# Issue order of the self-attention score, probability and mix steps in a hand-synchronised decoder kernel

A Trainium2 kernel in raw Bass, reviewed for correctness before it was run.

## The reference

~~~python
import numpy as np
import jax
import jax.numpy as jnp
def _softmax(x, axis=-1):
    return jax.nn.softmax(x, axis=axis)
def _gelu(x):
    return jax.nn.gelu(x, approximate=True)
def _silu(x):
    return jax.nn.silu(x)
def _sigmoid(x):
    return jax.nn.sigmoid(x)
def _layernorm(x, axis=-1, eps=1e-05):
    m = jnp.mean(x, axis=axis, keepdims=True)
    v = jnp.var(x, axis=axis, keepdims=True)
    return (x - m) / jnp.sqrt(v + eps)
def _scatter_add(tgt, idx, src, axis=0):
    return tgt.at[idx].add(src)
def _segment_sum(src, seg, n):
    return jax.ops.segment_sum(src, seg, n)
kernel_name = 'mk_decoder_preln_d1_seqx_r2_4d025f'
def setup_inputs(seed: int=0):
    np.random.seed(seed)
    _w = jnp.asarray
    def _rec_inputs():
        import jax
        import jax.numpy as jnp
        _rk = jax.random.key(seed)
        x = 0.0002417 + 0.9998 * jax.random.normal(jax.random.fold_in(_rk, 1), (32, 224, 512), jnp.float32)
        _lenS = 224 - jax.random.randint(jax.random.fold_in(_rk, 7), (32,), 0, max(1, 224 // 4) + 1, jnp.int32)
        _lenS2 = 750 - jax.random.randint(jax.random.fold_in(_rk, 8), (32,), 0, max(1, 750 // 4) + 1, jnp.int32)
        _ctx_1024P = jax.random.normal(jax.random.fold_in(_rk, 11), (32, 16, 512), jnp.float32)
        _ctx_1024c = jax.random.dirichlet(jax.random.fold_in(_rk, 511), 0.3 * jnp.ones((16,), jnp.float32), (32, 750))
        _ctx_1024t = jnp.einsum('bsk,bkd->bsd', _ctx_1024c, _ctx_1024P)
        _ctx_1024t = _ctx_1024t * jax.lax.rsqrt(jnp.mean(jnp.square(_ctx_1024t)) + 1e-12) * 0.953939
        ctx_1024 = 7.22013e-05 + 1.00017 * (_ctx_1024t + 0.3 * jax.random.normal(jax.random.fold_in(_rk, 611), (32, 750, 512), jnp.float32))
        return (x, ctx_1024)
    x, ctx_1024 = _rec_inputs()
    def _L0_attn_setup():
        import jax, jax.numpy as jnp
        import numpy as np
        NUM_HEADS = 16
        key = jax.random.key(seed)
        ks = jax.random.split(key, 6)
        B, S, D = (2, 1024, 512)
        x = jax.random.normal(ks[0], (B, S, D), dtype=jnp.float32)
        s = 1.0 / np.sqrt(D)
        Wq = jax.random.normal(ks[1], (D, D), dtype=jnp.float32) * s
        Wk = jax.random.normal(ks[2], (D, D), dtype=jnp.float32) * s
        Wv = jax.random.normal(ks[3], (D, D), dtype=jnp.float32) * s
        Wff = jax.random.normal(ks[4], (D, D), dtype=jnp.float32) * s
        bff = jax.random.normal(ks[5], (D,), dtype=jnp.float32) * 0.01
        return {'x': x, 'Wq': Wq, 'Wk': Wk, 'Wv': Wv, 'Wff': Wff, 'bff': bff}
    _L0_attn_all = _L0_attn_setup()
    _L0_attn_in = {k: v for k, v in _L0_attn_all.items() if k in ('Wq', 'Wk', 'Wv', 'Wff', 'bff')}
    del _L0_attn_all
    def _L0_xattn_setup():
        import jax, jax.numpy as jnp
        import numpy as np
        D_MODEL = 512
        B, S = (4, 1024)
        key = jax.random.key(seed)
        ks = jax.random.split(key, 10)
        s = 1.0 / np.sqrt(D_MODEL)
        return {'k': jax.random.normal(ks[0], (B, S, D_MODEL), jnp.float32), 'v': jax.random.normal(ks[1], (B, S, D_MODEL), jnp.float32), 'q': jax.random.normal(ks[2], (B, S, D_MODEL), jnp.float32), 'Wk': jax.random.normal(ks[3], (D_MODEL, D_MODEL), jnp.float32) * s, 'Wv': jax.random.normal(ks[4], (D_MODEL, D_MODEL), jnp.float32) * s, 'bv': jnp.zeros((D_MODEL,), jnp.float32), 'Wq': jax.random.normal(ks[5], (D_MODEL, D_MODEL), jnp.float32) * s, 'bq': jnp.zeros((D_MODEL,), jnp.float32), 'Wo': jax.random.normal(ks[6], (D_MODEL, D_MODEL), jnp.float32) * s, 'bo': jnp.zeros((D_MODEL,), jnp.float32)}
    _L0_xattn_all = _L0_xattn_setup()
    _L0_xattn_in = {k: v for k, v in _L0_xattn_all.items() if k in ('Wk', 'Wv', 'bv', 'Wq', 'bq', 'Wo', 'bo')}
    del _L0_xattn_all
    def _L0_ffn_setup():
        import math
        import jax, jax.numpy as jnp
        import numpy as np
        B, S, H, BOT, RD, N, K = (4, 1024, 512, 128, 48, 2048, 8)
        key = jax.random.key(seed)
        ks = jax.random.split(key, 12)
        hidden_states = jax.random.normal(ks[0], (B, S, H), jnp.float32)
        q_proj_w = jax.random.normal(ks[1], (BOT, H), jnp.float32) * (1.0 / math.sqrt(H))
        router_w = jax.random.normal(ks[2], (RD, BOT), jnp.float32) * (1.0 / math.sqrt(BOT))
        aux_keys = jax.random.normal(ks[3], (N, BOT), jnp.float32) * 0.01
        aux_values = jax.random.normal(ks[4], (N, H), jnp.float32) * 0.02
        reliability_mask = jax.random.uniform(ks[5], (N,), jnp.float32)
        unc_w1 = jax.random.normal(ks[6], (H // 4, H), jnp.float32) * (1.0 / math.sqrt(H))
        unc_b1 = jnp.zeros((H // 4,), jnp.float32)
        unc_w2 = jax.random.normal(ks[7], (1, H // 4), jnp.float32) * 0.02
        unc_b2 = jnp.zeros((1,), jnp.float32)
        gate_w1 = jnp.asarray(0.5, jnp.float32)
        gate_bias = jnp.asarray(-1.0, jnp.float32)
        return {'hidden_states': hidden_states, 'q_proj_w': q_proj_w, 'router_w': router_w, 'aux_keys': aux_keys, 'aux_values': aux_values, 'reliability_mask': reliability_mask, 'unc_w1': unc_w1, 'unc_b1': unc_b1, 'unc_w2': unc_w2, 'unc_b2': unc_b2, 'gate_w1': gate_w1, 'gate_bias': gate_bias}
    _L0_ffn_all = _L0_ffn_setup()
    _L0_ffn_in = {k: v for k, v in _L0_ffn_all.items() if k in ('q_proj_w', 'router_w', 'aux_keys', 'aux_values', 'reliability_mask', 'unc_w1', 'unc_b1', 'unc_w2', 'unc_b2', 'gate_w1', 'gate_bias')}
    del _L0_ffn_all
    return {'x': x, 'ctx_1024': ctx_1024, 'L0_attn_Wq': _L0_attn_in['Wq'], 'L0_attn_Wk': _L0_attn_in['Wk'], 'L0_attn_Wv': _L0_attn_in['Wv'], 'L0_attn_Wff': _L0_attn_in['Wff'], 'L0_attn_bff': _L0_attn_in['bff'], 'L0_xattn_Wk': _L0_xattn_in['Wk'], 'L0_xattn_Wv': _L0_xattn_in['Wv'], 'L0_xattn_bv': _L0_xattn_in['bv'], 'L0_xattn_Wq': _L0_xattn_in['Wq'], 'L0_xattn_bq': _L0_xattn_in['bq'], 'L0_xattn_Wo': _L0_xattn_in['Wo'], 'L0_xattn_bo': _L0_xattn_in['bo'], 'L0_ffn_q_proj_w': _L0_ffn_in['q_proj_w'], 'L0_ffn_router_w': _L0_ffn_in['router_w'], 'L0_ffn_aux_keys': _L0_ffn_in['aux_keys'], 'L0_ffn_aux_values': _L0_ffn_in['aux_values'], 'L0_ffn_reliability_mask': _L0_ffn_in['reliability_mask'], 'L0_ffn_unc_w1': _L0_ffn_in['unc_w1'], 'L0_ffn_unc_b1': _L0_ffn_in['unc_b1'], 'L0_ffn_unc_w2': _L0_ffn_in['unc_w2'], 'L0_ffn_unc_b2': _L0_ffn_in['unc_b2'], 'L0_ffn_gate_w1': _L0_ffn_in['gate_w1'], 'L0_ffn_gate_bias': _L0_ffn_in['gate_bias']}
def reference(x, ctx_1024, L0_attn_Wq, L0_attn_Wk, L0_attn_Wv, L0_attn_Wff, L0_attn_bff, L0_xattn_Wk, L0_xattn_Wv, L0_xattn_bv, L0_xattn_Wq, L0_xattn_bq, L0_xattn_Wo, L0_xattn_bo, L0_ffn_q_proj_w, L0_ffn_router_w, L0_ffn_aux_keys, L0_ffn_aux_values, L0_ffn_reliability_mask, L0_ffn_unc_w1, L0_ffn_unc_b1, L0_ffn_unc_w2, L0_ffn_unc_b2, L0_ffn_gate_w1, L0_ffn_gate_bias):
    import jax
    import jax.numpy as jnp
    def _L0_attn_ref(x, Wq, Wk, Wv, Wff, bff):
        import jax, jax.numpy as jnp
        import numpy as np
        NUM_HEADS = 16
        B, S, D = x.shape
        H = NUM_HEADS
        Dh = D // H
        q = x @ Wq.T * (1.0 / jnp.sqrt(jnp.asarray(D, x.dtype)))
        k = x @ Wk.T
        v = x @ Wv.T
        q = q.reshape(B, S, H, Dh)
        k = k.reshape(B, S, H, Dh)
        v = v.reshape(B, S, H, Dh)
        scores = jnp.einsum('bqhd,bkhd->bhqk', q, k)
        attn = jax.nn.softmax(scores, axis=-1)
        out = jnp.einsum('bhqk,bkhd->bqhd', attn, v).reshape(B, S, D)
        return out @ Wff.T + bff
    def _L0_xattn_ref(k, v, q, Wk, Wv, bv, Wq, bq, Wo, bo):
        import jax, jax.numpy as jnp
        import numpy as np
        D_MODEL = 512
        B, S = (4, 1024)
        kp = jnp.einsum('bsd,ed->bse', k, Wk)
        vp = jnp.einsum('bsd,ed->bse', v, Wv) + bv
        qp = jnp.einsum('bsd,ed->bse', q, Wq) + bq
        scale = 1.0 / jnp.sqrt(jnp.float32(kp.shape[-1]))
        scores = jnp.einsum('bqd,bkd->bqk', qp, kp) * scale
        probs = jax.nn.softmax(scores, axis=-1)
        ctx = jnp.einsum('bqk,bkd->bqd', probs, vp)
        return jnp.einsum('bqd,ed->bqe', ctx, Wo) + bo
    def _L0_ffn_ref(hidden_states, q_proj_w, router_w, aux_keys, aux_values, reliability_mask, unc_w1, unc_b1, unc_w2, unc_b2, gate_w1, gate_bias):
        import math
        import jax, jax.numpy as jnp
        import numpy as np
        B, S, H, BOT, RD, N, K = (4, 1024, 512, 128, 48, 2048, 8)
        query = jnp.einsum('bsh,dh->bsd', hidden_states, q_proj_w)
        rq = jnp.einsum('bsd,rd->bsr', query, router_w)
        rk = jnp.einsum('nd,rd->nr', aux_keys, router_w)
        scores = jnp.einsum('bsr,nr->bsn', rq, rk) / math.sqrt(RD)
        scores = scores + reliability_mask[None, None, :]
        top_scores, top_idx = jax.lax.top_k(scores, K)
        mean = hidden_states.mean(axis=-1, keepdims=True)
        variance = ((hidden_states - mean) ** 2).mean(axis=-1)
        log_var = jnp.log1p(variance)
        normalized_var = log_var / (log_var.mean() + 1e-06)
        h1 = jax.nn.gelu(jnp.einsum('bsh,fh->bsf', hidden_states, unc_w1) + unc_b1, approximate=False)
        learned = (jnp.einsum('bsf,of->bso', h1, unc_w2) + unc_b2)[..., 0]
        uncertainty = jnp.clip(normalized_var * 0.5 + jax.nn.sigmoid(learned) * 2.5, 0.0, 5.0)
        gate = jax.nn.sigmoid(gate_w1 * uncertainty + gate_bias)
        w = jax.nn.softmax(top_scores, axis=-1)
        v = aux_values[top_idx]
        agg = jnp.einsum('bsk,bskh->bsh', w, v)
        out = hidden_states + gate[..., None] * agg
        return out
    x = x + _L0_attn_ref(_layernorm(x, axis=-1), L0_attn_Wq, L0_attn_Wk, L0_attn_Wv, L0_attn_Wff, L0_attn_bff)
    x = x + _L0_xattn_ref(ctx_1024, ctx_1024, _layernorm(x, axis=-1), L0_xattn_Wk, L0_xattn_Wv, L0_xattn_bv, L0_xattn_Wq, L0_xattn_bq, L0_xattn_Wo, L0_xattn_bo)
    x = x + _L0_ffn_ref(_layernorm(x, axis=-1), L0_ffn_q_proj_w, L0_ffn_router_w, L0_ffn_aux_keys, L0_ffn_aux_values, L0_ffn_reliability_mask, L0_ffn_unc_w1, L0_ffn_unc_b1, L0_ffn_unc_w2, L0_ffn_unc_b2, L0_ffn_gate_w1, L0_ffn_gate_bias)
    return x
_drawn_inputs = setup_inputs
def setup_inputs(seed=0):
    import zlib
    import numpy as np
    out = dict(_drawn_inputs(seed))
    spreads = {'L0_xattn_bv': (0.0, 0.1),
     'L0_xattn_bq': (0.0, 0.45),
     'L0_xattn_bo': (0.0, 0.1),
     'L0_ffn_unc_b1': (0.0, 0.8)}
    factors = {'L0_attn_Wq': 3.088,
     'L0_attn_Wk': 3.016,
     'L0_attn_bff': 6.089,
     'L0_ffn_q_proj_w': 8.0,
     'L0_ffn_router_w': 8.0,
     'L0_ffn_aux_keys': 8.0,
     'L0_ffn_aux_values': 8.0,
     'L0_ffn_unc_w1': 8.0,
     'L0_ffn_unc_w2': 8.0}
    for name, (base, spread) in spreads.items():
        noise = np.random.default_rng([zlib.crc32(name.encode()), seed]).standard_normal(out[name].shape)
        drawn = base * np.exp(spread * noise) if base else spread * noise
        out[name] = jnp.asarray(drawn.astype(out[name].dtype))
    for name, factor in factors.items():
        out[name] = (out[name] * factor).astype(out[name].dtype)
    return out
~~~

## The kernel before

This version deadlocked:

~~~text
DeadlockException: Deadlock detected!
simulate(): machine quiescent with 57 timeline(s) still parked — deadlock:
  core 0 I-1953: parked on SemWait { wait: SyncWait { sync_type: semaphore, id: 100, ant_name: Some("A_full0"), wait_mode: sem_ge_imm, wait_value: Some(5), wait_reg: None }, receive_overhead_ns: 7 }
  core 0 I-1955: parked on DeviceAcquire { device: Engine { engine: DVE, component: WAIT_STAGE }, role: OTHER, parts: DeviceParts { mask: 65535, mode: 0 } }
  core 0 I-1956: parked on DeviceAcquire { device: Engine { engine: DVE, component: WAIT_STAGE }, role: OTHER, parts: DeviceParts { mask: 65535, mode: 0 } }
  core 0 I-1957: parked on DeviceAcquire { device: Engine { engine: DVE, component: WAIT_STAGE }, role: OTHER, parts: DeviceParts { mask: 65535, mode: 0 } }
  core 0 I-1958: parked on DeviceAcquire { device: Engine { engine: DVE, component: WAIT_STAGE }, role: OTHER, parts: DeviceParts { mask: 65535, mode: 0 } }
  core 0 I-1959: parked on DeviceAcquire { device: Engine { engine: DVE, component: WAIT_STAGE }, role: OTHER, parts: DeviceParts { mask: 65535, mode: 0 } }
  core 0 I-1961: parked on DeviceAcquire { device: Engine { engine: DVE, component: WAIT_STAGE }, role: OTHER, parts: DeviceParts { mask: 65535, mode: 0 } }
  core 0 I-1963: parked on DeviceAcquire { device: Engine { engine: DVE, component: WAIT_STAGE }, role: OTHER, parts: DeviceParts { mask: 65535, mode: 0 } }
[cut]
~~~

Parts that the change does not touch are left out, as marked.

~~~python
from contextlib import ExitStack
import concourse.bass as bass
from concourse import mybir
F32 = mybir.dt.float32
F32R = mybir.dt.float32r
I32 = mybir.dt.int32
U32 = mybir.dt.uint32
ALL = slice(None)
ALU = mybir.AluOpType
ACT = mybir.ActivationFunctionType
AX_X = mybir.AxisListType.X
AX_XY = mybir.AxisListType.XY
P = 128
B, S, D = 32, 224, 512
C = D // P
T, R = 2, S // 2
H = 16
DH = D // H
HB = P // DH
NB = H // HB
UNITS = NB * T
SK = 750
KC = 6
KP = SK // KC
HK = SK // 2
N, K8, RD = 2048, 8, 48
BOT = 128
LO = 64
RS = LO + RD
KG = 2
PARTS = K8 // KG
CHUNKS = T * PARTS
BANK = 512
EPS = 1e-5
RSQRT_SEED = 1597463007.0
BANKS = {"A": 4, "X": 2, "F": 2}
ORDER = (
    ("X", "norm", 0), ("X", "ctx", 0), ("X", "ctx", 1), ("X", "turn", 0), ("F", "norm", 0),
    ("X", "query", 0), ("F", "turn", 0), ("A", "norm", 0), ("F", "route", 0), ("G", "sum", 0), ("G", "sum", 1),
    ("A", "turn", 0), ("X", "score", 0), ("F", "learn", 0), ("A", "qk", 0), ("X", "score", 1),
    ("F", "score", 0), ("A", "qk", 1), ("G", "sum", 2), ("A", "value", 0),
    ("A", "score", 0), ("X", "prob", 0), ("A", "score", 1), ("X", "prob", 1), ("A", "prob", 0),
    ("X", "mix", 0), ("G", "sum", 3), ("F", "top", 0),
    ("A", "score", 2), ("A", "mix", 0), ("A", "prob", 1), ("G", "sum", 4), ("A", "qk", 2), ("G", "sum", 5),
    ("A", "score", 3), ("A", "mix", 1), ("A", "prob", 2), ("X", "mix", 1), ("G", "sum", 6),
    ("A", "score", 4), ("A", "mix", 2), ("A", "prob", 3), ("G", "sum", 7), ("F", "score", 1), ("A", "qk", 3),
    ("A", "score", 5), ("A", "mix", 3), ("A", "prob", 4), ("X", "out", 0), ("F", "top", 1),
    ("A", "score", 6), ("A", "mix", 4), ("A", "prob", 5), ("A", "score", 7), ("A", "mix", 5),
    ("A", "prob", 6), ("A", "mix", 6), ("A", "prob", 7), ("X", "out", 1), ("A", "mix", 7),
    ("A", "turn_out", 0), ("A", "out", 0),
)
FILLS = {("A", "turn"): 2, ("A", "qk"): 1, ("A", "value"): 2, ("A", "score"): 2, ("A", "prob"): 2,
         ("A", "mix"): 1, ("A", "turn_out"): 2, ("A", "out"): 2,
         ("X", "ctx"): 4, ("X", "turn"): 2, ("X", "query"): 2, ("X", "score"): 2, ("X", "prob"): 2,
         ("X", "mix"): 1, ("X", "out"): 1,
         ("F", "turn"): 2, ("F", "route"): 1, ("F", "learn"): 1, ("F", "score"): 4}
FILL = {}
JOBS = {"A": 0, "X": 0, "F": 0}
for _s, _step, _arg in ORDER:
    if (_s, _step) in FILLS:
        FILL[_s, _step, _arg] = JOBS[_s]
        JOBS[_s] += FILLS[_s, _step]
assert all(JOBS[_s] % BANKS[_s] == 0 for _s in JOBS)
A_STEPS, X_STEPS, F_STEPS, G_STEPS = 21, 15, 18, 12
def build(nc, x, ctx, attn_wq, attn_wk, attn_wv, attn_wff, attn_bff, x_wk, x_wv, x_bv, x_wq, x_bq,
          x_wo, x_bo, q_proj_w, router_w, aux_keys, aux_values, mask, unc_w1, unc_b1, unc_w2,
          unc_b2, gate_w1, gate_bias, out):
    stack = ExitStack()
    with stack:
        def sb(name, shape, dt=F32):
            return stack.enter_context(nc.sbuf_tensor(name, shape, dt))
        def sem(name):
            return stack.enter_context(nc.semaphore(name))
        base_dram = nc.dram_tensor("base_scratch", [B, S, D], F32).ap()
        agg_dram = nc.dram_tensor("agg_scratch", [B, S, D], F32).ap()
        (wqT, wkT, wvT, wffT) = (
            (sb(n + "_hi", [P, C, D], F32R), sb(n + "_lo", [P, C, D], F32R)) for n in ("wqT", "wkT", "wvT", "wffT"))
        m1, m2 = sb("m1", [P, C * D]), sb("m2", [P, C * D])
        rkS = sb("rkS", [RS, N], F32R)
        rkL = sb("rkL", [RD + 1, N], F32R)
        routeT = sb("routeT", [P, C, RS])
        unc1T = sb("unc1T", [P, C, BOT])
        ident = sb("ident", [P, P])
        bff = sb("bff", [R, D])
        cb = sb("cb", [R, D])
        bvc, bqc, gb = (sb(n, [P, C]) for n in ("bvc", "bqc", "gb"))
        b1c, w2c = sb("b1c", [P, 1]), sb("w2c", [P, 1])
        b2c, gwc, gbc = (sb(n, [R, 1]) for n in ("b2c", "gwc", "gbc"))
        xa = sb("xa", [R, T, D])
        xo = sb("xo", [R, T, D])
        xT = (sb("xT_hi", [P, C, S], F32R), sb("xT_lo", [P, C, S], F32R))
        qm = (sb("qm_hi", [P, 2, HB, S], F32R), sb("qm_lo", [P, 2, HB, S], F32R))
        kT = (sb("kT_hi", [P, 2, S], F32R), sb("kT_lo", [P, 2, S], F32R))
        va = sb("va", [R, T, H, DH + 1])
        nmax = sb("nmax", [R, 2, HB])
        rsum = sb("rsum", [R, UNITS, HB])
        big = sb("big", [P, C * SK])
        pa = big[0:R, 0:HB * S].rearrange("p (h s) -> p h s", h=HB)
        paT = big[0:R, HB * S:3 * HB * S].rearrange("p (a t h q) -> p a t h q", a=2, t=T, h=HB)
        cxT = big[:, :].rearrange("p (c k) -> p c k", c=C)
        x1 = sb("x1", [R, T, D])
        nx = sb("nx", [R, T * SK])
        xnx = nx[:, 0:T * D].rearrange("p (t d) -> p t d", t=T)
        xnf = xnx
        px = nx[:, :].rearrange("p (t k) -> p t k", t=T)
        xnxT = sb("xnxT", [P, C, S])
        uT = xnxT
        gT = sb("gT", [P, C, S])
        cx = sb("cx", [P, KC * D])
        cxv = cx[0:KP, :].rearrange("p (j d) -> p j d", j=KC)
        pT = sb("pT", [P, KC, S])
        pxT = pT[0:KP, :, :]
        xnfT = pT[:, 0:C, :]
        xmax = sb("xmax", [R, T])
        xsum = sb("xsum", [R, T, 2])
        xrec = sb("xrec", [R, T])
        x2 = sb("x2", [R, T, D])
        rqS = sb("rqS", [RS, S], F32R)
        sc = sb("sc", [P, N])
        h1 = sc[0:BOT, 0:S]
        top = sb("top", [R, T, K8])
        ntop = sb("ntop", [R, T])
        idx = sb("idx", [R, T, K8], U32)
        wt = sb("wt", [R, T, K8])
        wsum = sb("wsum", [R, T])
        vg = sb("vg", [P, KG * D])
        vgv = vg[0:R, :].rearrange("p (k d) -> p k d", k=KG)
        agg = sb("agg", [R, D])
        stats = {s: sb(f"stats_{s}", [R, T, 6]) for s in "AXF"}
        mv = {s: sb(f"mv_{s}", [R, T, 2]) for s in "AXF"}
        ve = {s: sb(f"ve_{s}", [R, T]) for s in "AXF"}
        rstd = {s: sb(f"rstd_{s}", [R, T]) for s in "AXF"}
        tmp = {s: sb(f"tmp_{s}", [R, T]) for s in "AXF"}
        var_all = sb("var_all", [R, B * T])
        gate = sb("gate", [R, B * T])
        lsum = sb("lsum", [R, 1])
        lsums = gT[0:R, 0, 0:R]
        rmean = sb("rmean", [R, 1])
        psA = stack.enter_context(nc.psum_tensor("psA", [P, BANKS["A"], BANK], F32))
        psX = stack.enter_context(nc.psum_tensor("psX", [P, BANKS["X"], BANK], F32))
        psF = stack.enter_context(nc.psum_tensor("psF", [P, BANKS["F"], BANK], F32))
        ps = {"A": psA, "X": psX, "F": psF}
        banks, jobs = BANKS, JOBS
        full = {s: [sem(f"{s}_full{k}") for k in range(n)] for s, n in banks.items()}
        drained = {s: [sem(f"{s}_drained{k}") for k in range(n)] for s, n in banks.items()}
        setup_loaded = [sem(f"setup_loaded{k}") for k in range(5)]
        setup_full, setup_drained = sem("setup_full"), sem("setup_drained")
        const_step, const_ready = sem("const_step"), sem("const_ready")
        small_step, setup_step = sem("small_step"), sem("setup_step")
        waited = sem("waited")
        x_loaded, ctx_loaded = sem("x_loaded"), sem("ctx_loaded")
        xa_normed, xa_biased = sem("xa_normed"), sem("xa_biased")
        x1_normed, x1_biased = sem("x1_normed"), sem("x1_biased")
        x2_normed, base_ready, base_stored = sem("x2_normed"), sem("base_ready"), sem("base_stored")
        a_maxed, x_maxed = sem("a_maxed"), sem("x_maxed")
        sc_searched, top_ready, top_exped = sem("sc_searched"), sem("top_ready"), sem("top_exped")
        gathered, summed, agg_stored = sem("gathered"), sem("summed"), sem("agg_stored")
        xT_hi, qk_hi, oT_hi, rq_hi = sem("xT_hi"), sem("qk_hi"), sem("oT_hi"), sem("rq_hi")
        small_loaded, mask_loaded = sem("small_loaded"), sem("mask_loaded")
        steps = {s: sem(f"dve_step_{s}") for s in "AXFG"}
        log_done, lsum_spread, mean_full = sem("log_done"), sem("lsum_spread"), sem("mean_full")
        tail_step, gate_ready = sem("tail_step"), sem("gate_ready")
        logit_done, clip_ready = sem("logit_done"), sem("clip_ready")
        def wait(eng, s, value):
            if not (isinstance(value, int) and value <= 0):
                eng.wait_ge(s, value)
        def apart(eng):
            eng.sem_inc(waited, 1)
        def bank(s, j):
            return ps[s][:, j % banks[s], :]
        def nth(s, j, b):
            return jobs[s] // banks[s] * b + j // banks[s]
        def wait_free(eng, s, j, b):
            wait(eng, drained[s][j % banks[s]], nth(s, j, b))
        def wait_full(eng, s, j, b):
            wait(eng, full[s][j % banks[s]], nth(s, j, b) + 1)
        def wait_drained(eng, s, j, b):
            wait(eng, drained[s][j % banks[s]], nth(s, j, b) + 1)
        def pipeline(eng, step):
            def iteration(i):
                batch = {"A": i, "X": i - 1, "F": i - 2, "G": i - 3}
                for s, name, arg in ORDER:
                    b = batch[s]
                    outside = isinstance(b, int) and not 0 <= b < B
                    if (s, name) in step and not outside:
                        step[s, name](b, arg)
            for i in range(3):
                iteration(i)
            with eng.Fori(3, B - 1) as i:
                iteration(i)
            for i in range(B - 1, B + 3):
                iteration(i)
        def row(t, b):
            return t[b, :, :] if isinstance(b, int) else t[bass.ds(b, 1), :, :].rearrange("a s d -> (a s) d")
        def tiles(a):
            return a.rearrange("(t r) d -> r t d", r=R)
        def columns(a, b):
            return a[:, T * b:T * b + T] if isinstance(b, int) else a[:, bass.ds(T * b, T)]
        def weight(a):
            return a[:, 0:C * D].rearrange("p (c d) -> p c d", c=C)
        at_cx, at_m1, at_sc, at_big = weight(cx), weight(m1), weight(sc), weight(big)
        woT = at_big
        keys, keysT = cx[:, 0:N].rearrange("p (c d) -> p c d", d=BOT), big[:, 0:N]
        qw, uw1, rw = sc[:, 0:D], sc[:, D:2 * D], sc[0:RD, 2 * D:2 * D + BOT]
        rk32 = cx[0:RS, 0:N]
        rwT = gT[:, 0, 0:RS]
        bv_rows = uT[:, :, 0:R]
        m1v, m2v = weight(m1), weight(m2)
        WEIGHTS, WO, MIXED = 16, 16 + 4, 20 + 4 + 1 + 4 + 1
        ROUTER, FILLED = MIXED + 1 + 1 + 4 + 4, MIXED + 1 + 1 + 4 + 4 + 1
        READY = FILLED + 2
        SMALL = 9
        ring = [(w[0:R, 0:T * D].rearrange("p (t d) -> p t d", t=T),
                 w[0:R, T * D:2 * T * D].rearrange("p (t d) -> p t d", t=T)) for w in (m1, m2, cx, sc)]
        RING = len(ring)
        tail_loaded = [sem(f"tail_loaded{k}") for k in range(RING)]
        tail_added = [sem(f"tail_added{k}") for k in range(RING)]
        tail_stored = [sem(f"tail_stored{k}") for k in range(RING)]
        block = stack.enter_context(nc.Block())
        @block.sync
        def _(sp):
            def rows(w):
                return w.rearrange("(c p) d -> p c d", p=P)
            def small(dst, src):
                sp.dma_start(dst, src).then_inc(small_loaded, 16)
            for place, w in zip((at_cx, at_m1, at_sc, at_big), (attn_wq, attn_wk, attn_wv, attn_wff)):
                sp.dma_start(place, rows(w)).then_inc(setup_loaded[0], 16)
            with nc.allow_non_contiguous_dma(reason="bias columns, once"):
                small(bvc[:, :], x_bv.rearrange("(c p) -> p c", p=P))
                small(bqc[:, :], x_bq.rearrange("(c p) -> p c", p=P))
                small(b1c[:, :], unc_b1.rearrange("(p a) -> p a", a=1))
                small(w2c[:, :], unc_w2.rearrange("a p -> p a"))
            small(bff[:, :], attn_bff.partition_broadcast(R))
            small(cb[:, :], x_bo.partition_broadcast(R))
            small(b2c[:, :], unc_b2.partition_broadcast(R))
            small(gwc[:, :], gate_w1.partition_broadcast(R))
            small(gbc[:, :], gate_bias.partition_broadcast(R))
            sp.dma_start(xa[:, :, :], tiles(row(x, 0))).then_inc(x_loaded, 16)
            sp.wait_ge(setup_drained, WEIGHTS)
            for place, w in zip((at_cx, at_m1, at_sc), (x_wo, x_wv, x_wq)):
                sp.dma_start(place, rows(w)).then_inc(setup_loaded[1], 16)
            sp.wait_ge(setup_drained, WO)
            sp.dma_start(at_cx, rows(x_wk)).then_inc(setup_loaded[2], 16)
            sp.wait_ge(setup_drained, MIXED)
            sp.dma_start(keys, aux_keys.rearrange("(c p) d -> p c d", p=P)).then_inc(setup_loaded[3], 16)
            sp.dma_start(qw, q_proj_w).then_inc(setup_loaded[3], 16)
            sp.dma_start(uw1, unc_w1).then_inc(setup_loaded[3], 16)
            sp.dma_start(rw, router_w).then_inc(setup_loaded[3], 16)
            sp.wait_ge(setup_drained, ROUTER)
# ... lines 250 to 252 left out
            def next_ctx(b, part):
                if part == 0 or (isinstance(b, int) and b == B - 1):
                    return
                wait_full(sp, "X", FILL["X", "mix", 1], b)
                sp.dma_start(cxv, row(ctx, b + 1).rearrange("(p j) d -> p j d", j=KC)).then_inc(ctx_loaded, 16)
            def next_x(b, _):
# ... lines 259 to 265 left out
            def store_agg(b, c):
                if c % PARTS == PARTS - 1:
                    t = c // PARTS
                    sp.wait_ge(summed, CHUNKS * b + c + 1)
                    sp.dma_start(tiles(row(agg_dram, b))[:, t, :], agg[:, :]).then_inc(agg_stored, 16)
            pipeline(sp, {("X", "mix"): next_ctx, ("A", "out"): next_x, ("F", "norm"): store_base,
                          ("G", "sum"): store_agg})
            sp.wait_ge(base_stored, 16 * B)
            sp.wait_ge(agg_stored, 16 * T * B)
# ... lines 275 to 283 left out
        def _(pool):
# ... lines 285 to 323 left out
            pipeline(pool, {("A", "norm"): bias_x, ("X", "norm"): bias_x1, ("F", "norm"): add_base,
                            ("G", "sum"): next_gather, ("F", "top"): first_gather})
        @block.scalar
        def _(act):
# ... lines 328 to 338 left out
            def turn_hi(name, hi_ready):
# ... lines 340 to 344 left out
                return step
            def qk(b, k):
                j = FILL["A", "qk", k]
                wait_full(act, "A", j, b)
                for h in range(HB):
# ... lines 350 to 356 left out
            def exp_scores(b, u):
                if u >= 1:
                    wait_full(act, "A", FILL["A", "prob", u - 1] + 1, b)
                for j in range(2):
                    job = FILL["A", "score", u] + j
                    act.wait_ge(a_maxed, 2 * UNITS * b + 2 * u + j + 1)
                    for h in (2 * j, 2 * j + 1):
# ... lines 364 to 366 left out
            def probs_turned(b, u):
                j = FILL["A", "prob", u]
                copy_out("A", j, b, paT[:, u % 2, 0, :, :], bank("A", j)[0:R, 0:HB * R].rearrange("p (h q) -> p h q", h=HB))
            def ctx_turned(b, part):
# ... lines 371 to 382 left out
            def x_exp(b, t):
# ... lines 384 to 386 left out
                for j in range(2):
                    job = FILL["X", "score", t] + j
                    nc.scalar.activation(px[:, t, j * HK:(j + 1) * HK], bank("X", job)[0:R, 0:HK], ACT.Exp,
                                         bias=xmax[:, t:t + 1], accum_out=xsum[:, t, j:j + 1])\
                        .then_inc(drained["X"][job % banks["X"]], 1)
            def x_probs_turned(b, t):
                j = FILL["X", "prob", t]
                copy_out("X", j, b, pxT[:, 0:3, t * R:(t + 1) * R],
                         bank("X", j)[0:KP, 0:3 * R].rearrange("p (j q) -> p j q", j=3))
            def x_mixed(b, part):
                j = FILL["X", "mix", part]
                copy_out("X", j, b, uT[:, 2 * part:2 * part + 2, :], chunks("X", j))
            def route(b, _):
# ... lines 400 to 405 left out
            def f_score(b, t):
                wait(act, sc_searched, T * b + t)
                for n in range(4):
                    j = FILL["F", "score", t] + n
                    copy_out("F", j, b, sc[0:R, n * BANK:(n + 1) * BANK], bank("F", j)[0:R, :])
            def f_top(b, t):
                act.wait_ge(top_ready, T * b + t + 1)
                wait(act, summed, CHUNKS * (b - 1) + PARTS * (t + 1))
                nc.scalar.activation(wt[:, t, :], top[:, t, :], ACT.Exp, bias=ntop[:, t:t + 1],
                                     accum_out=wsum[:, t:t + 1]).then_inc(top_exped, 1)
            act.wait_ge(small_loaded, 16 * SMALL)
            act.wait_ge(setup_drained, READY)
            act.wait_ge(const_ready, 2)
            pipeline(act, {("A", "turn"): turn_hi("turn", xT_hi), ("A", "turn_out"): turn_hi("turn_out", oT_hi),
                           ("A", "qk"): qk, ("A", "value"): value, ("A", "score"): exp_scores, ("A", "prob"): probs_turned,
                           ("X", "ctx"): ctx_turned, ("X", "turn"): turn("X", "turn", xnxT), ("X", "query"): query,
                           ("X", "score"): x_exp, ("X", "prob"): x_probs_turned, ("X", "mix"): x_mixed,
                           ("F", "turn"): turn("F", "turn", xnfT), ("F", "route"): route, ("F", "score"): f_score,
                           ("F", "top"): f_top})
            act.wait_ge(steps["F"], F_STEPS * B)
            nc.scalar.activation(var_all[:, :], var_all[:, :], ACT.Ln, bias=1.0, accum_out=lsum[:, :])\
# ... lines 427 to 439 left out
        def _(dve):
# ... lines 441 to 478 left out
            def x_norm(b, _):
                for t in range(T):
                    wait_drained(dve, "A", FILL["A", "out", 0] + t, b)
                wait_full(dve, "X", FILL["X", "prob", 1] + 1, b - 1)
                norm("X", b, x1, xnx, x1_normed)
            def f_norm(b, _):
                for t in range(T):
                    wait_drained(dve, "X", FILL["X", "out", t], b)
                if isinstance(b, int) and b == B - 1:
                    wait_full(dve, "X", FILL["X", "prob", 1] + 1, b)
                else:
                    wait_full(dve, "X", FILL["X", "turn", 0] + 1, b + 1)
# ... lines 491 to 505 left out
            def turn_lo(name, hi_ready):
# ... lines 507 to 513 left out
                return step
            def qk(b, k):
                j = FILL["A", "qk", k]
                dve.wait_ge(qk_hi, NB * b + k + 1)
                for h in range(HB):
# ... lines 519 to 521 left out
            def maxima(b, u):
                for j in range(2):
                    job = FILL["A", "score", u] + j
                    wait_full(dve, "A", job, b)
                    nc.vector.tensor_reduce(nmax[:, u % 2, 2 * j:2 * j + 2],
                                            bank("A", job)[0:R, 0:2 * S].rearrange("p (h s) -> p h s", h=2),
                                            AX_X, ALU.max, negate=True).then_inc(a_maxed, 1)
            def probs_turned(b, u):
                j = FILL["A", "prob", u] + 1
                wait_full(dve, "A", j, b)
                nc.vector.tensor_copy(paT[:, u % 2, 1, :, :], bank("A", j)[0:R, 0:HB * R].rearrange("p (h q) -> p h q", h=HB))\
                    .then_inc(drained["A"][j % banks["A"]], 1)
            def mixed(b, u):
                k, t = divmod(u, T)
                j = FILL["A", "mix", u]
                wait_full(dve, "A", j, b)
                src = bank("A", j)[0:R, 0:HB * (DH + 1)].rearrange("p (h d) -> p h d", h=HB)
# ... lines 539 to 552 left out
            def x_maxima(b, t):
                for j in range(2):
                    wait_full(dve, "X", FILL["X", "score", t] + j, b)
                nc.vector.tensor_reduce(xmax[:, t:t + 1], psX[0:R, :, 0:HK], AX_XY, ALU.max, negate=True).then_inc(x_maxed, 1)
            def x_probs_turned(b, t):
                j = FILL["X", "prob", t] + 1
                wait_full(dve, "X", j, b)
                nc.vector.tensor_copy(pxT[:, 3:6, t * R:(t + 1) * R], bank("X", j)[0:KP, 0:3 * R].rearrange("p (j q) -> p j q", j=3))\
# ... lines 561 to 582 left out
            def f_top(b, t):
                for n in range(4):
                    wait_drained(dve, "F", FILL["F", "score", t] + n, b)
                apart(dve)
                mark("F", nc.vector.max(top[:, t, :], sc[0:R, :]))
                settle("F", b)
                nc.vector.tensor_scalar(ntop[:, t:t + 1], top[:, t, 0:1], -1.0, None, ALU.mult).then_inc(top_ready, 1)
                nc.vector.max_index(idx[:, t, :], top[:, t, :], sc[0:R, :]).then_inc(sc_searched, 1)
                assert t == 0 or count["F"] == F_STEPS
            def g_sum(b, c):
# ... lines 593 to 659 left out
            lo(rkL[:, :], rk32[0:RD + 1, :], rkS[0:RD + 1, :]).then_inc(setup_drained, 1)
            pipeline(dve, {("A", "norm"): a_norm, ("A", "turn"): turn_lo("turn", xT_hi), ("A", "qk"): qk,
                           ("A", "score"): maxima, ("A", "prob"): probs_turned, ("A", "mix"): mixed,
                           ("A", "turn_out"): turn_lo("turn_out", oT_hi), ("A", "out"): a_out,
                           ("X", "norm"): x_norm, ("X", "score"): x_maxima, ("X", "prob"): x_probs_turned, ("X", "out"): x_out,
                           ("F", "norm"): f_norm, ("F", "route"): route, ("F", "learn"): learn, ("F", "top"): f_top,
                           ("G", "sum"): g_sum})
            dve.wait_ge(log_done, 1)
            nc.vector.tensor_copy(lsums, lsum[:, :].to_broadcast([R, R])).then_inc(lsum_spread, 1)
# ... lines 669 to 689 left out
        def _(pe):
# ... lines 691 to 717 left out
            def heads_done(b):
                wait_drained(pe, "A", FILL["A", "mix", UNITS - 1], b)
            def qk(b, k):
                if k == 0:
                    wait_drained(pe, "A", FILL["A", "turn", 0] + 1, b)
                j = FILL["A", "qk", k]
                wait_free(pe, "A", j, b)
                for n, w in enumerate((wqT, wkT)):
# ... lines 726 to 739 left out
            def scores(b, u):
                k, t = divmod(u, T)
                wait_drained(pe, "A", FILL["A", "qk", k], b)
                for j in range(2):
                    job = FILL["A", "score", u] + j
                    wait_free(pe, "A", job, b)
                    for h in range(2):
# ... lines 747 to 749 left out
            def probs(b, u):
                wait_drained(pe, "A", FILL["A", "score", u] + 1, b)
                for t in range(T):
                    j = FILL["A", "prob", u] + t
                    wait_free(pe, "A", j, b)
                    for h in range(HB):
                        last = turned(bank("A", j)[0:R, h * R:(h + 1) * R], pa[:, h, t * R:(t + 1) * R])
                    filled("A", j, last)
            def mixed(b, u):
                k, j = u // T, FILL["A", "mix", u]
                for t in range(T):
                    wait_drained(pe, "A", FILL["A", "prob", u] + t, b)
                if u == 0:
                    wait_drained(pe, "A", FILL["A", "value", 0] + 1, b)
# ... lines 764 to 788 left out
            def x_scores(b, t):
# ... lines 790 to 792 left out
                for j in range(2):
                    job = FILL["X", "score", t] + j
                    wait_free(pe, "X", job, b)
                    filled("X", job, product(bank("X", job)[0:R, 0:HK],
                                             [(gT[:, c, t * R:(t + 1) * R], cxT[:, c, j * HK:(j + 1) * HK]) for c in range(C)]))
            def x_probs(b, t):
                for j in range(2):
                    wait_drained(pe, "X", FILL["X", "score", t] + j, b)
                for j in range(2):
                    job = FILL["X", "prob", t] + j
                    wait_free(pe, "X", job, b)
                    for k in range(3):
# ... lines 805 to 807 left out
            def x_mix(b, part):
                if part == 0:
                    for j in range(2):
                        wait_drained(pe, "X", FILL["X", "prob", 1] + j, b)
                job = FILL["X", "mix", part]
                wait_free(pe, "X", job, b)
                for k in range(2):
# ... lines 815 to 818 left out
            def x_out(b, t):
                if t == 0:
                    wait_drained(pe, "X", FILL["X", "mix", 1], b)
                job = FILL["X", "out", t]
                wait_free(pe, "X", job, b)
# ... lines 824 to 838 left out
            def f_scores(b, t):
                tile = slice(t * R, (t + 1) * R)
                for n in range(4):
                    j = FILL["F", "score", t] + n
                    cols = slice(n * BANK, (n + 1) * BANK)
                    wait_free(pe, "F", j, b)
# ... lines 845 to 895 left out
            pipeline(pe, {("A", "turn"): turn("A", "turn", xo, normed(xa_normed)),
                          ("A", "turn_out"): turn("A", "turn_out", xo, heads_done),
                          ("X", "turn"): turn("X", "turn", xnx, normed(x1_normed)),
                          ("F", "turn"): turn("F", "turn", xnf, normed(x2_normed)),
                          ("A", "qk"): qk, ("A", "value"): rows_times("value", wvT), ("A", "score"): scores,
                          ("A", "prob"): probs, ("A", "mix"): mixed, ("A", "out"): rows_times("out", wffT),
                          ("X", "ctx"): ctx_turn, ("X", "query"): query, ("X", "score"): x_scores,
                          ("X", "prob"): x_probs, ("X", "mix"): x_mix, ("X", "out"): x_out,
                          ("F", "route"): route, ("F", "learn"): learn, ("F", "score"): f_scores})
            pe.wait_ge(lsum_spread, 1)
            wait_free(pe, "F", 0, B)
            product(bank("F", 0)[0:R, 0:1], [(lsums, va[:, 0, 0, DH:DH + 1])]).then_inc(mean_full, 1)
_INS = ['x', 'ctx_1024', 'L0_attn_Wq', 'L0_attn_Wk', 'L0_attn_Wv', 'L0_attn_Wff', 'L0_attn_bff', 'L0_xattn_Wk',
# ... lines 909 to 911 left out
def kernel(**inputs):
# ... lines 913 to 917 left out
    for name in _INS:
# ... lines 919 to 922 left out
        args.append(nc.dram_tensor(f"in_{name}", a.shape, mybir.dt.from_np(a.dtype), kind="ExternalInput").ap())
    out = nc.dram_tensor("out", [B, S, D], F32, kind="ExternalOutput").ap()
# ... lines 925 to 927 left out
~~~

## The change

The kernel runs self-attention, cross-attention and the memory FFN as software-pipelined streams. One `ORDER` list fixes both each engine's program order and the PSUM job number of every step. This version places each `("A", "prob", u-1)` directly after `("A", "score", u)` and moves the mix of the unit before it behind that. The transposes that release `pa` then take the banks next after the two score banks, so they no longer need a bank whose release depends on them.

~~~diff
--- before.py
+++ after.py
@@ -40,14 +40,15 @@
     ("A", "turn", 0), ("X", "score", 0), ("F", "learn", 0), ("A", "qk", 0), ("X", "score", 1),
     ("F", "score", 0), ("A", "qk", 1), ("G", "sum", 2), ("A", "value", 0),
     ("A", "score", 0), ("X", "prob", 0), ("A", "score", 1), ("X", "prob", 1), ("A", "prob", 0),
     ("X", "mix", 0), ("G", "sum", 3), ("F", "top", 0),
-    ("A", "score", 2), ("A", "mix", 0), ("A", "prob", 1), ("G", "sum", 4), ("A", "qk", 2), ("G", "sum", 5),
-    ("A", "score", 3), ("A", "mix", 1), ("A", "prob", 2), ("X", "mix", 1), ("G", "sum", 6),
-    ("A", "score", 4), ("A", "mix", 2), ("A", "prob", 3), ("G", "sum", 7), ("F", "score", 1), ("A", "qk", 3),
-    ("A", "score", 5), ("A", "mix", 3), ("A", "prob", 4), ("X", "out", 0), ("F", "top", 1),
-    ("A", "score", 6), ("A", "mix", 4), ("A", "prob", 5), ("A", "score", 7), ("A", "mix", 5),
-    ("A", "prob", 6), ("A", "mix", 6), ("A", "prob", 7), ("X", "out", 1), ("A", "mix", 7),
+    ("A", "score", 2), ("A", "prob", 1), ("G", "sum", 4), ("A", "mix", 0), ("A", "qk", 2), ("G", "sum", 5),
+    ("A", "score", 3), ("A", "prob", 2), ("X", "mix", 1), ("G", "sum", 6), ("A", "mix", 1),
+    ("A", "score", 4), ("A", "prob", 3), ("G", "sum", 7), ("F", "score", 1), ("A", "mix", 2), ("A", "qk", 3),
+    ("A", "score", 5), ("A", "prob", 4), ("X", "out", 0), ("F", "top", 1), ("A", "mix", 3),
+    ("A", "score", 6), ("A", "prob", 5), ("A", "mix", 4),
+    ("A", "score", 7), ("A", "prob", 6), ("A", "mix", 5), ("A", "prob", 7), ("A", "mix", 6), ("X", "out", 1),
+    ("A", "mix", 7),
     ("A", "turn_out", 0), ("A", "out", 0),
 )
 FILLS = {("A", "turn"): 2, ("A", "qk"): 1, ("A", "value"): 2, ("A", "score"): 2, ("A", "prob"): 2,
          ("A", "mix"): 1, ("A", "turn_out"): 2, ("A", "out"): 2,
~~~

## The check

The check is the build for the chip, then a run in the instruction-level simulator with its race detector on. The run must end, and the outputs must be finite and agree with the reference within bounds. The ways it can end:

A. it passes
B. a data race: two accesses to the same memory (SBUF, PSUM or DRAM) that nothing orders, a PSUM bank conflict among them
C. a semaphore race: a wait that different increments can meet, or an increment or clear that is not ordered with a wait and can change what the wait sees
D. deadlock or hang: instructions wait on each other for ever, whether the build finds the cycle, the simulator stops, or the run times out
E. NaN or inf turns up in an output or on the way
F. wrong values: finite, but they differ from the reference by more than the check allows
G. a read of memory that was never written or still holds another tile's data, or an access out of bounds
H. the build refuses the kernel: no space, an operand or instruction that the hardware rules do not allow, or a check of the builder such as low-precision accumulation
I. the chip stops the program with an error

## The review, before the run

**What stopped the old order.** Stream A has 52 jobs on 4 banks. In the old order score 2 held jobs 12 and 13, mix 0 held 14, and prob 1 held 15 and 16. Job 16 needs bank 0, which is freed when `exp_scores` drains job 12. `exp_scores(b, 2)` first executes `wait_full(act, "A", FILL["A", "prob", u - 1] + 1, b)`, which is job 16 itself. `A_full0 >= 5` is that job's fill, so the log agrees.

**New numbering.**
- turn 0-1, qk 2, 3, value 4-5, score 6-7, 8-9, prob0 10-11
- score2 12-13, prob1 14-15, mix0 16, qk2 17
- score3 18-19, prob2 20-21, mix1 22
- score4 23-24, prob3 25-26, mix2 27, qk3 28
- score5 29-30, prob4 31-32, mix3 33
- score6 34-35, prob5 36-37, mix4 38
- score7 39-40, prob6 41-42, mix5 43, prob7 44-45, mix6 46, mix7 47
- turn_out 48-49, out 50-51

Each step still appears once. 52 is 13 per bank, so `nth` stays exact on every trip, and the X, F and G sequences are unchanged.

**Forward wait, worked for each u.** Only `exp_scores` waits on a later position, so prob(u-1) must need nothing drained at or after ACT's score u.
- u=1: jobs 10, 11 need 6, 7 (exp 0).
- u=2: 14, 15 need 10, 11 (prob 0).
- u=3: 20, 21 need 16, 17 (mix 0, qk 2). Both are finished on DVE before the score 3 maxima, and ACT's half of qk 2 precedes score 3.
- u=4: 25, 26 need 21, 22.
- u=5: 31, 32 need 27, 28.
- u=6: 36, 37 need 32, 33.
- u=7: 41, 42 need 37, 38.

Every one is drained at an earlier position. The mixes close too: mix 0 (16) needs job 12, released by exp 2 after prob 1, which PE has already issued. Mix 5 (43) needs job 39, released by exp 7 after prob 6. Prob 7 needs 40 and 41.

**Other streams in the gaps.** F score 1 needs ACT to drain as PE fills two banks; ACT arrives after prob 3, which PE issues earlier. `f_top` waits for G sums 3 and 7, which still precede F top 0 and F top 1. X out 0 needs X mix 1, already drained by ACT.

**Buffers.**
- - `pa`: the explicit prob wait guards each rewrite from u = 1 on.
- `paT` has two slots. prob(u+2) follows mix(u) in every case, and prob 7 follows mix 5 directly. DVE has already waited for that mix. ACT waits for a later PE fill, relying on in-order matmul completion, as `filled` on the last instruction already does.
- `nmax` has two slots. PE's probs(u), which waits for `FILL["A", "score", u] + 1` to drain, precedes scores(u+2), so exp(u) has read its slot.
- `qm`/`kT`: qk 2 follows scores 0 and 1, qk 3 follows scores 2 and 3; score 4 and score 6 follow their qk.
- `big`: X ctx and X score still come before A score 0; mix 7 precedes the next X ctx on PE.
- `xo`: turn_out waits for mix 7 through `heads_done`.

**Semaphores.** ACT and DVE share `drained`, but each bank's next drain follows a fill that waited for the previous one, so the increments are ordered. `full` comes only from PE. Marked DVE steps of stream A keep their relative order, so `A_STEPS` and `settle` are unaffected.

**PSUM conflicts.** Refill follows drain; ACT exp follows `a_maxed`, and qk low follows `qk_hi`. The Trainium skill's PSUM page forbids even two readers on one bank and quadrant; these waits keep ACT and DVE apart.

**Shapes and numerics.** No operand changed. The widest A fills seen are 448 columns, inside a 512-column bank.

**Least trust.** The parts this kernel could not reach while it hung in batch 0 deserve it: X/F/G interplay, omitted bodies such as `g_sum` and the gathers, and final accuracy including top-8 selection. The visible aliases (`nx`, `pT`, `sc`) are ordered.

Chances: A 0.81, B 0.05, C 0.01, D 0.06, E 0.01, F 0.04, G 0.01, H 0.01, I 0.00.

Forecast: A

## The result

The version passed the check.

## Why

**The deadlock.** Stream A has four banks, `"A": 4`, and each fill whose code is printed first waits for the drain of the job four before it (`wait_free`).

In the old order, ACT reaches `("A", "score", 2)` before `("A", "prob", 1)`. At score 2, `exp_scores` starts with `wait_full(act, "A", FILL["A", "prob", u - 1] + 1, b)`. PE fills that job only at the later step.

Counting the old `ORDER` gives score 2 = jobs 12 and 13, mix 0 = 14, prob 1 = 15 and 16. Job 16 is on bank 0, so PE waits there for `A_drained0` to reach 4. The fourth drain is job 12's, which ACT does after its wait. ACT therefore waits for PE's fill, and PE waits for ACT's drain.

The report's `Some("A_full0")` with `wait_value: Some(5)` is the fifth fill of bank 0, which is job 16 in batch 0. DVE's `probs_turned` for unit 1 makes the same wait. The printed line does not name its engine, and the rest of the report is cut.

**The repair.** With prob(u-1) directly behind score(u), its last job is score(u)'s first job plus three, one short of the same bank. For u = 2 these are jobs 15 and 12. The old order had a mix between them at every u from 2 to 7, so the distance was four each time. The hang at u = 2 hid the other five, which were not run alone.

The banks prob(u-1) now needs are all drained by steps that stand before score(u) in the list. At u = 3, for example, jobs 20 and 21 need 16 (mix 0) and 17 (qk 2). Mix 0 needs bank 0 back from job 12. ACT frees it once job 15 is filled, and PE issues job 15 before mix 0.

**The slip that would break it.** Any one-bank A step between score(u) and prob(u-1) would do it. `("A", "qk", 2)` moved directly behind score 3 would make score 3 jobs 17 and 18 and leave prob 2 at jobs 20 and 21; its last job, 21, would wait for job 17, held by ACT. This was not run.

**What the later mix could have harmed.** `paT` has two slots, `u % 2`, so mix(u) must precede prob(u+2). It does in every case; mix 5 before prob 7 is the closest. ACT's rewrite waits for a PE fill issued after that mix. The Trainium skill's page on TensorE says matmuls complete in program order. Had mix 5 been placed after prob 7, slot 1 could have been rewritten before it was read.

`pa` is guarded by the same forward wait that caused the hang, so removing that wait would have exchanged the deadlock for a race. `xo` is guarded by `heads_done`, which waits for mix 7.

**The other streams.** X, F and G keep their own sequences. F score 1 fills four jobs on two banks, and ACT reaches it right after prob 3, which PE has already issued.

**What is not settled.** Batch 0 of the old run had only stream A in its first iteration, so that run says nothing on the overlap with X, F and G. The pass covers it as a whole, without showing which wait is tight. How far the values lay inside the bounds is not shown, nor is the speed of the new order.

## On a chip

The pass leaves open a run on the chip, which is not shown. The Trainium skill's PSUM page says that engines meeting in one bank and quadrant, two readers included, end in `PSUM_COLLISION`; the code keeps DVE's maxima and ACT's exp apart with `a_maxed`, and the simulator's race detector found no gap. Real ScalarE table error and its effect on the result were not measured here.

## The review in hindsight

The forecast was right. The step that decided it was "Only `exp_scores` waits on a later position", followed by the list of jobs for each u with the two banks each prob needs. That reduced the deadlock question to seven short cases, and each came out at an earlier position.

It also checked what the new order could damage (`paT`, `pa`, `nmax`) instead of stopping once the hang was explained.

One small imprecision: "`A_full0 >= 5` is that job's fill, so the log agrees" stands right after ACT's wait, as if the log showed ACT. DVE's `probs_turned` waits on the same value, and the printed neighbours are parked in the DVE wait stage. The line confirms the job, not the engine, and the conclusion does not depend on it.

The list of cases could have been stated as one rule: score and prob adjacent gives a distance of three jobs on four banks, while any A step between them that fills a bank gives at least four.

## What to carry to other kernels

When one list sets both each engine's program order and the bank of each job, number the jobs again after every reordering. For each wait on a step later in the list, check that the awaited job's bank is not freed by the waiting engine after that same wait; here one job between two steps made the distance equal to the bank count and hung the kernel. Then check the buffers with few slots, since moving a consumer later can place it behind the next write. A run that hangs does not reach the later steps, so look for the same pattern there too.
